# Moving part of layer 1's transposed-probability evacuation from VectorE to ScalarE in the tail, with later statistics for the last two tiles

A Trainium2 kernel in raw Bass, reviewed for correctness before it was run.

## The reference

~~~python
import numpy as np
import jax
import jax.numpy as jnp
def _softmax(x, axis=-1):
    return jax.nn.softmax(x, axis=axis)
def _gelu(x):
    return jax.nn.gelu(x, approximate=True)
def _silu(x):
    return jax.nn.silu(x)
def _sigmoid(x):
    return jax.nn.sigmoid(x)
def _layernorm(x, axis=-1, eps=1e-05):
    m = jnp.mean(x, axis=axis, keepdims=True)
    v = jnp.var(x, axis=axis, keepdims=True)
    return (x - m) / jnp.sqrt(v + eps)
def _scatter_add(tgt, idx, src, axis=0):
    return tgt.at[idx].add(src)
def _segment_sum(src, seg, n):
    return jax.ops.segment_sum(src, seg, n)
kernel_name = 'mk_cond_seq_d2_seqx_r4_2b03b8'
def setup_inputs(seed: int=0):
    np.random.seed(seed)
    _w = jnp.asarray
    def _rec_inputs():
        import jax
        import jax.numpy as jnp
        _rk = jax.random.key(seed)
        x = -0.0003929 + 0.9999 * jax.random.normal(jax.random.fold_in(_rk, 1), (32, 64, 512), jnp.float32)
        _lenS = 64 - jax.random.randint(jax.random.fold_in(_rk, 7), (32,), 0, max(1, 64 // 4) + 1, jnp.int32)
        _lenS2 = 64 - jax.random.randint(jax.random.fold_in(_rk, 8), (32,), 0, max(1, 64 // 4) + 1, jnp.int32)
        pos_BxS = jnp.broadcast_to(jnp.arange(64, dtype=jnp.int32), (32, 64))
        cond_2048 = 0.00782532 + 1.00527 * jax.random.normal(jax.random.fold_in(_rk, 12), (32, 512), jnp.float32)
        return (x, pos_BxS, cond_2048)
    x, pos_BxS, cond_2048 = _rec_inputs()
    def _L0_cond_setup():
        import jax, jax.numpy as jnp
        import numpy as np
        HIDDEN, NQ, NKV, HD, INTER = (512, 8, 1, 64, 2048)
        B, S = (4, 512)
        EPS = 1e-06
        ROPE_BASE = 10000.0
        def ada_rms(x, t, w, tw):
            n = x * jax.lax.rsqrt(jnp.mean(jnp.square(x), axis=-1, keepdims=True) + EPS)
            scale = t @ tw.T
            return n * (w * (1.0 + scale))[:, None, :]
        def apply_rope(x, pos_ids):
            half = HD // 2
            inv_freq = 1.0 / ROPE_BASE ** (jnp.arange(0, HD, 2, dtype=jnp.float32) / HD)
            ang = pos_ids.astype(jnp.float32)[:, :, None] * inv_freq
            cos = jnp.concatenate([jnp.cos(ang), jnp.cos(ang)], axis=-1)[:, None]
            sin = jnp.concatenate([jnp.sin(ang), jnp.sin(ang)], axis=-1)[:, None]
            x1, x2 = (x[..., :half], x[..., half:])
            rot = jnp.concatenate([-x2, x1], axis=-1)
            return x * cos + rot * sin
        key = jax.random.key(seed)
        ks = jax.random.split(key, 12)
        f32 = jnp.float32
        inp = {'x': jax.random.normal(ks[0], (B, S, HIDDEN), f32), 'pos_ids': jnp.broadcast_to(jnp.arange(S, dtype=jnp.int32), (B, S)), 'time_emb': jax.random.normal(ks[1], (B, HIDDEN), f32), 'ln1_w': jnp.ones((HIDDEN,), f32), 'ln1_tw': jax.random.normal(ks[2], (HIDDEN, HIDDEN), f32) * 0.02, 'ln2_w': jnp.ones((HIDDEN,), f32), 'ln2_tw': jax.random.normal(ks[3], (HIDDEN, HIDDEN), f32) * 0.02, 'Wq': jax.random.normal(ks[4], (NQ * HD, HIDDEN), f32) * 0.02, 'Wk': jax.random.normal(ks[5], (NKV * HD, HIDDEN), f32) * 0.02, 'Wv': jax.random.normal(ks[6], (NKV * HD, HIDDEN), f32) * 0.02, 'Wo': jax.random.normal(ks[7], (HIDDEN, NQ * HD), f32) * 0.02, 'Wg': jax.random.normal(ks[8], (INTER, HIDDEN), f32) * 0.02, 'Wu': jax.random.normal(ks[9], (INTER, HIDDEN), f32) * 0.02, 'Wd': jax.random.normal(ks[10], (HIDDEN, INTER), f32) * 0.02}
        return inp
    _L0_cond_all = _L0_cond_setup()
    _L0_cond_in = {k: v for k, v in _L0_cond_all.items() if k in ('ln1_w', 'ln1_tw', 'ln2_w', 'ln2_tw', 'Wq', 'Wk', 'Wv', 'Wo', 'Wg', 'Wu', 'Wd')}
    del _L0_cond_all
    def _L1_cond_setup():
        import jax, jax.numpy as jnp
        import numpy as np
        D_MODEL = 512
        N_HEADS = 16
        N_KV_HEADS = 4
        HEAD_DIM = D_MODEL // N_HEADS
        N_GROUPS = N_HEADS // N_KV_HEADS
        BLOCK_SIZE = 128
        WINDOW = 64
        GLOBAL_EVERY = 64
        LATENT = 128
        ROPE_THETA = 10000.0
        LN_EPS = 1e-05
        def _rope_tables(T, dtype):
            freqs = 1.0 / ROPE_THETA ** (jnp.arange(0, HEAD_DIM, 2, dtype=jnp.float32) / HEAD_DIM)
            emb = jnp.arange(T, dtype=jnp.float32)[:, None] * freqs[None, :]
            cos = jnp.concatenate([jnp.cos(emb), jnp.cos(emb)], axis=-1).astype(dtype)
            sin = jnp.concatenate([jnp.sin(emb), jnp.sin(emb)], axis=-1).astype(dtype)
            return (cos, sin)
        def _rotate_half(x):
            h = x.shape[-1] // 2
            return jnp.concatenate([-x[..., h:], x[..., :h]], axis=-1)
        def _sparse_mask(T):
            idx = jnp.arange(T)
            blk = idx // BLOCK_SIZE
            future_block = blk[None, :] > blk[:, None]
            outside_window = jnp.abs(idx[None, :] - idx[:, None]) > WINDOW
            global_visible = jnp.broadcast_to((idx % GLOBAL_EVERY == 0)[None, :], (T, T))
            return outside_window & ~global_visible | future_block
        key = jax.random.key(seed)
        ks = jax.random.split(key, 9)
        B, T = (2, 512)
        s = 0.02
        return {'x': jax.random.normal(ks[0], (B, T, D_MODEL), jnp.float32), 't_emb': jax.random.normal(ks[1], (B, D_MODEL), jnp.float32), 'W_ada': jax.random.normal(ks[2], (2 * D_MODEL, D_MODEL), jnp.float32) * s, 'b_ada': jnp.zeros((2 * D_MODEL,), jnp.float32), 'Wq': jax.random.normal(ks[3], (N_HEADS * HEAD_DIM, D_MODEL), jnp.float32) * s, 'Wkd': jax.random.normal(ks[4], (LATENT, D_MODEL), jnp.float32) * s, 'Wku': jax.random.normal(ks[5], (N_KV_HEADS * HEAD_DIM, LATENT), jnp.float32) * s, 'Wvu': jax.random.normal(ks[6], (N_KV_HEADS * HEAD_DIM, LATENT), jnp.float32) * s, 'Wo': jax.random.normal(ks[7], (D_MODEL, N_HEADS * HEAD_DIM), jnp.float32) * s}
    _L1_cond_all = _L1_cond_setup()
    _L1_cond_in = {k: v for k, v in _L1_cond_all.items() if k in ('W_ada', 'b_ada', 'Wq', 'Wkd', 'Wku', 'Wvu', 'Wo')}
    del _L1_cond_all
    return {'x': x, 'pos_BxS': pos_BxS, 'cond_2048': cond_2048, 'L0_cond_ln1_w': _L0_cond_in['ln1_w'], 'L0_cond_ln1_tw': _L0_cond_in['ln1_tw'], 'L0_cond_ln2_w': _L0_cond_in['ln2_w'], 'L0_cond_ln2_tw': _L0_cond_in['ln2_tw'], 'L0_cond_Wq': _L0_cond_in['Wq'], 'L0_cond_Wk': _L0_cond_in['Wk'], 'L0_cond_Wv': _L0_cond_in['Wv'], 'L0_cond_Wo': _L0_cond_in['Wo'], 'L0_cond_Wg': _L0_cond_in['Wg'], 'L0_cond_Wu': _L0_cond_in['Wu'], 'L0_cond_Wd': _L0_cond_in['Wd'], 'L1_cond_W_ada': _L1_cond_in['W_ada'], 'L1_cond_b_ada': _L1_cond_in['b_ada'], 'L1_cond_Wq': _L1_cond_in['Wq'], 'L1_cond_Wkd': _L1_cond_in['Wkd'], 'L1_cond_Wku': _L1_cond_in['Wku'], 'L1_cond_Wvu': _L1_cond_in['Wvu'], 'L1_cond_Wo': _L1_cond_in['Wo']}
def reference(x, pos_BxS, cond_2048, L0_cond_ln1_w, L0_cond_ln1_tw, L0_cond_ln2_w, L0_cond_ln2_tw, L0_cond_Wq, L0_cond_Wk, L0_cond_Wv, L0_cond_Wo, L0_cond_Wg, L0_cond_Wu, L0_cond_Wd, L1_cond_W_ada, L1_cond_b_ada, L1_cond_Wq, L1_cond_Wkd, L1_cond_Wku, L1_cond_Wvu, L1_cond_Wo):
    import jax
    import jax.numpy as jnp
    def _L0_cond_ref(x, pos_ids, time_emb, ln1_w, ln1_tw, ln2_w, ln2_tw, Wq, Wk, Wv, Wo, Wg, Wu, Wd):
        import jax, jax.numpy as jnp
        import numpy as np
        HIDDEN, NQ, NKV, HD, INTER = (512, 8, 1, 64, 2048)
        B, S = (4, 512)
        EPS = 1e-06
        ROPE_BASE = 10000.0
        def ada_rms(x, t, w, tw):
            n = x * jax.lax.rsqrt(jnp.mean(jnp.square(x), axis=-1, keepdims=True) + EPS)
            scale = t @ tw.T
            return n * (w * (1.0 + scale))[:, None, :]
        def apply_rope(x, pos_ids):
            half = HD // 2
            inv_freq = 1.0 / ROPE_BASE ** (jnp.arange(0, HD, 2, dtype=jnp.float32) / HD)
            ang = pos_ids.astype(jnp.float32)[:, :, None] * inv_freq
            cos = jnp.concatenate([jnp.cos(ang), jnp.cos(ang)], axis=-1)[:, None]
            sin = jnp.concatenate([jnp.sin(ang), jnp.sin(ang)], axis=-1)[:, None]
            x1, x2 = (x[..., :half], x[..., half:])
            rot = jnp.concatenate([-x2, x1], axis=-1)
            return x * cos + rot * sin
        b, s, _ = x.shape
        g = NQ // NKV
        res = x
        h = ada_rms(x, time_emb, ln1_w, ln1_tw)
        q = (h @ Wq.T).reshape(b, s, NQ, HD).transpose(0, 2, 1, 3)
        k = (h @ Wk.T).reshape(b, s, NKV, HD).transpose(0, 2, 1, 3)
        v = (h @ Wv.T).reshape(b, s, NKV, HD).transpose(0, 2, 1, 3)
        q = apply_rope(q, pos_ids)
        k = apply_rope(k, pos_ids)
        qg = q.reshape(b, NKV, g, s, HD)
        scores = jnp.einsum('bkgsd,bktd->bkgst', qg, k) / jnp.sqrt(jnp.float32(HD))
        attn = jax.nn.softmax(scores, axis=-1)
        ctx = jnp.einsum('bkgst,bktd->bkgsd', attn, v)
        ctx = ctx.reshape(b, NQ, s, HD).transpose(0, 2, 1, 3).reshape(b, s, NQ * HD)
        x = res + ctx @ Wo.T
        res = x
        h = ada_rms(x, time_emb, ln2_w, ln2_tw)
        mlp = jax.nn.silu(h @ Wg.T) * (h @ Wu.T) @ Wd.T
        return res + mlp
    def _L1_cond_ref(x, t_emb, W_ada, b_ada, Wq, Wkd, Wku, Wvu, Wo):
        import jax, jax.numpy as jnp
        import numpy as np
        D_MODEL = 512
        N_HEADS = 16
        N_KV_HEADS = 4
        HEAD_DIM = D_MODEL // N_HEADS
        N_GROUPS = N_HEADS // N_KV_HEADS
        BLOCK_SIZE = 128
        WINDOW = 64
        GLOBAL_EVERY = 64
        LATENT = 128
        ROPE_THETA = 10000.0
        LN_EPS = 1e-05
        def _rope_tables(T, dtype):
            freqs = 1.0 / ROPE_THETA ** (jnp.arange(0, HEAD_DIM, 2, dtype=jnp.float32) / HEAD_DIM)
            emb = jnp.arange(T, dtype=jnp.float32)[:, None] * freqs[None, :]
            cos = jnp.concatenate([jnp.cos(emb), jnp.cos(emb)], axis=-1).astype(dtype)
            sin = jnp.concatenate([jnp.sin(emb), jnp.sin(emb)], axis=-1).astype(dtype)
            return (cos, sin)
        def _rotate_half(x):
            h = x.shape[-1] // 2
            return jnp.concatenate([-x[..., h:], x[..., :h]], axis=-1)
        def _sparse_mask(T):
            idx = jnp.arange(T)
            blk = idx // BLOCK_SIZE
            future_block = blk[None, :] > blk[:, None]
            outside_window = jnp.abs(idx[None, :] - idx[:, None]) > WINDOW
            global_visible = jnp.broadcast_to((idx % GLOBAL_EVERY == 0)[None, :], (T, T))
            return outside_window & ~global_visible | future_block
        B, T, C = x.shape
        proj = t_emb @ W_ada.T + b_ada
        scale, shift = (proj[:, :C], proj[:, C:])
        mu = jnp.mean(x, axis=-1, keepdims=True)
        var = jnp.mean(jnp.square(x - mu), axis=-1, keepdims=True)
        h = (x - mu) * jax.lax.rsqrt(var + LN_EPS)
        h = h * (1.0 + scale[:, None, :]) + shift[:, None, :]
        q = (h @ Wq.T).reshape(B, T, N_HEADS, HEAD_DIM).transpose(0, 2, 1, 3)
        c_kv = h @ Wkd.T
        k = (c_kv @ Wku.T).reshape(B, T, N_KV_HEADS, HEAD_DIM).transpose(0, 2, 1, 3)
        v = (c_kv @ Wvu.T).reshape(B, T, N_KV_HEADS, HEAD_DIM).transpose(0, 2, 1, 3)
        cos, sin = _rope_tables(T, x.dtype)
        cos, sin = (cos[None, None], sin[None, None])
        q = q * cos + _rotate_half(q) * sin
        k = k * cos + _rotate_half(k) * sin
        k_exp = jnp.repeat(k, N_GROUPS, axis=1)
        v_exp = jnp.repeat(v, N_GROUPS, axis=1)
        mask = _sparse_mask(T)
        scores = jnp.einsum('bhtd,bhsd->bhts', q, k_exp) / jnp.sqrt(jnp.asarray(HEAD_DIM, x.dtype))
        scores = jnp.where(mask[None, None], jnp.asarray(-jnp.inf, x.dtype), scores)
        attn = jax.nn.softmax(scores, axis=-1)
        y = jnp.einsum('bhts,bhsd->bhtd', attn, v_exp)
        out = y.transpose(0, 2, 1, 3).reshape(B, T, C) @ Wo.T
        return x + out
    x = _L0_cond_ref(x, pos_BxS, cond_2048, L0_cond_ln1_w, L0_cond_ln1_tw, L0_cond_ln2_w, L0_cond_ln2_tw, L0_cond_Wq, L0_cond_Wk, L0_cond_Wv, L0_cond_Wo, L0_cond_Wg, L0_cond_Wu, L0_cond_Wd)
    x = _L1_cond_ref(x, cond_2048, L1_cond_W_ada, L1_cond_b_ada, L1_cond_Wq, L1_cond_Wkd, L1_cond_Wku, L1_cond_Wvu, L1_cond_Wo)
    return x
_drawn_inputs = setup_inputs
def setup_inputs(seed=0):
    import zlib
    import numpy as np
    out = dict(_drawn_inputs(seed))
    spreads = {'L0_cond_ln1_w': (1.0, 0.6), 'L0_cond_ln2_w': (1.0, 0.2), 'L1_cond_b_ada': (0.0, 0.8)}
    factors = {'L0_cond_ln1_tw': 4.042,
     'L0_cond_Wq': 6.386,
     'L0_cond_Wk': 6.358,
     'L1_cond_W_ada': 2.734,
     'L1_cond_Wq': 8.0,
     'L1_cond_Wku': 8.0}
    for name, (base, spread) in spreads.items():
        noise = np.random.default_rng([zlib.crc32(name.encode()), seed]).standard_normal(out[name].shape)
        drawn = base * np.exp(spread * noise) if base else spread * noise
        out[name] = jnp.asarray(drawn.astype(out[name].dtype))
    for name, factor in factors.items():
        out[name] = (out[name] * factor).astype(out[name].dtype)
    return out
~~~

## The kernel before

This version passed the check below.

Parts that the change does not touch are left out, as marked.

~~~python
from contextlib import ExitStack
import numpy as np
import concourse.bass as bass
from concourse import mybir
F32 = mybir.dt.float32
F32R = mybir.dt.float32r
I32 = mybir.dt.int32
ALU = mybir.AluOpType
ACT = mybir.ActivationFunctionType
AX_X = mybir.AxisListType.X
P = 128
S = 64
TB = 512
FILL0 = {s: (4, 4, 4) for s in range(5, 16)}
FILL1 = {-1: (4, 2, 2, 2, 2), 0: (4, 2, 4, 2, 0), **{u: (4, 2, 2, 2, 2) for u in range(1, 9)}}
HEAD, TAIL = 4, 9
RING = 3
W = 4
TURN_P0, TURN_Q0, TURN_X2 = HEAD + 1, HEAD + 2, HEAD
FIRST_WITH_Y = 12
PREP0 = {2: 0, 3: 1, 4: 2, 5: 3, 6: 4, 7: 5, 8: 6, 9: 7, 11: 8, 12: 9, 13: 10, 14: 11}
PREP1 = {-1: 12, 0: 13, 1: 14, 2: 15}
# ... lines 23 to 28 left out
def build(nc, x, xT, pos, condT, ln1_w, ln1_twT, ln2_w, ln2_twT, WqkvT, WoT, gu, WdT,
          adaT, b_ada, Wq1T, Wkd, wkvuT, Wo1T, invf, rope1, ident, out):
    D = WoT.shape[0]
    KT = D // P
    NTOK = x.shape[0]
    NT = NTOK // P
    NB = NTOK // S
    NG = gu.shape[0]
    NBLK = NTOK // TB
    TPB = TB // P
    NN = NG * NBLK
    NP = NN // 2
# ... lines 41 to 45 left out
    TWO_PI = 2 * np.pi
# ... lines 47 to 49 left out
    ROUND = 12582912.0
    with ExitStack() as ctx:
        def sb(name, shape, dt=F32, into=ctx):
            return into.enter_context(nc.sbuf_tensor(name, shape, dt))
        def sem(name):
            return ctx.enter_context(nc.semaphore(name))
# ... lines 56 to 72 left out
        (dq0, dq1, dp0, dp1, dx, dy) = [
            nc.dram_tensor("turned_" + n, [NT, P, cols], F32).ap()
# ... lines 75 to 77 left out
        ps = ctx.enter_context(nc.psum_tensor("ps", [P, 8, 512], F32))
        XB = (0, 1, 2, 3)
        BG, BU, BD = 4, 5, (6, 7)
        YB = (4, 5, 6, 7)
# ... lines 82 to 134 left out
        yc, ycl = sb("yc", [P, KT, P], F32R), sb("ycl", [P, KT, P], F32R)
        smx1 = sb("smx1", [P, 3, 4 * KT])
        (ld_pos, ld_cond, ld_lnw, ld_bada, ld_x0, ld_x1, ld_x2, ld_x2t, ld_idn, ld_wo, ld_x3, ld_x6, ld_ln2, ld_ada, ld_rope1,
         ld_w1) = [sem("ld_" + n) for n in "pos cond lnw bada x0 x1 x2 x2t idn wo x3 x6 ln2 ada rope1 w1".split()]
        ld_ln1 = [sem(f"ld_ln1_{m}") for m in range(KT)]
        ld_qkv = [sem(f"ld_qkv{k}") for k in range(KT)]
        ld_xt = [sem(f"ld_xt{i}") for i in range(2)]
        ld_gu = [sem(f"ld_gu{i}") for i in range(2)]
        ld_wd = [sem(f"ld_wd{i}") for i in range(2)]
        (a_tq, a_tp, a_tx, b_tq, b_tp, b_ty, st_q0, st_q1, st_p0, st_p1, st_x, st_y,
         ld_q0, ld_q1, ld_p0, ld_p1, ld_x2T, ld_yT) = [sem(n) for n in (
             "a_tq a_tp a_tx b_tq b_tp b_ty st_q0 st_q1 st_p0 st_p1 st_x st_y "
             "ld_q0 ld_q1 ld_p0 ld_p1 ld_x2T ld_yT").split()]
        ada_mm, ada_sb, ada_T, ada_done, zeroed = [sem(n) for n in "ada_mm ada_sb ada_T ada_done zeroed".split()]
        ang_step, ang_ready, rope_tab = sem("ang_step"), sem("ang_ready"), sem("rope_tab")
        w0h, w0l, w0ol = sem("w0h"), sem("w0l"), sem("w0ol")
        a_kr = sem("a_kr")
        w1h, w1l, w1f = sem("w1h"), sem("w1l"), sem("w1f")
        (a_ssq, a_ms, a_rstd, a_cs, a_hf, a_hh, a_hl, a_qkv, a_rope, a_v, a_qr, a_qkT, a_qT, a_kT,
         a_sc, a_max, a_ds, a_ex, a_sum, a_rec, a_p, a_pTr, a_pT, a_ctx, a_ch, a_cl, a_wo, a_x,
         a_ssq2, a_ms2, a_rstd2, a_xn2, a_x2T, a_gf, a_h2h, a_h2l) = [sem("a_" + n) for n in (
            "ssq ms rstd cs hf hh hl qkv rope v qr qkT qT kT sc max ds ex sum rec p pTr pT ctx ch cl "
            "wo x ssq2 ms2 rstd2 xn2 x2T gf h2h h2l").split()]
        (m_guh, m_gul, m_wdh, m_wdl, m_gate, m_up, m_sg, m_af, m_ah, m_al, m_down, m_x) = [
            sem("m_" + n) for n in "guh gul wdh wdl gate up sg af ah al down x".split()]
        (b_bn, b_mv, b_var, b_rstd, b_nb, b_xn, b_xT, b_yf, b_hh, b_hl, b_qkv, b_rope, b_qks,
         b_v, b_qkd, b_qkT, b_qka, b_qkb, b_sc, b_max, b_ds, b_ex,
         b_sum, b_rec, b_p, b_pTr, b_pTa, b_pTb, b_ctx, b_ch, b_cl, b_wo, b_out, b_st) = [
            sem("b_" + n) for n in (
            "bn mv var rstd nb xn xT yf hh hl qkv rope qks v qkd qkT qka qkb sc "
            "max ds ex sum rec p pTr pTa pTb ctx ch cl wo out st").split()]
        def bank(k):
            return ps[:, k, :]
        def qkv_banks(t):
            return BD if t == 1 else XB
        def by_feature(ap):
            return ap.rearrange("p (k n) -> p k n", k=KT)
        def by_block(ap):
            return ap.rearrange("p (k f q) -> p q k f", q=W, f=B32)
        def turned(tile, cols):
            return tile[:, 0:cols].rearrange("p (q k f) -> p q k f", q=W, f=B32)
        def words(ap):
            return ap.rearrange("p w k f -> p k w f")
        def in_words(ap):
            return ap.rearrange("p k (w f) -> p k w f", w=W)
        def by_word(ap):
            return ap.rearrange("p (w f) -> p w f", w=W)
        def by_entry(ap):
            return ap.rearrange("p k (b s) -> p k b s", b=2)
        def scale_of(tab, t):
            return tab[:, :, 2 * t:2 * t + 2].unsqueeze(3).broadcast_to([P, KT, 2, S])
        def in_layer(t):
            return 0 <= t < NT
        def down_bank(q, i):
            return (BG, BU)[i - 2] if q == NP - 1 and i >= 2 else BD[i % 2]
        def downs_before(n):
            return TPB * ((n - RING) // 2 + 1) if n >= RING else 0
        def ctx_bank(t, b):
            return (BG, BU)[b] if t <= HEAD else XB[2 + b]
        def from_entries(at, k):
            return ps[:, at:at + 2, 0:S * k].rearrange("p b (j q) -> p b j q", j=k)
        def entries(ap):
            return ap.rearrange("p j (b q) -> p b j q", b=2)
        def of_all(ap):
            return ap.rearrange("p k f -> p (k f)")
        def last_queries(b):
            return qkT1[:, :, :, :].rearrange("p w k f -> p (w k f)")[:, D // 2 * b:D // 2 * (b + 1)]
        def last_keys(b):
            return qkT1[:, :, :, :].rearrange("p w k f -> p (w k f)")[:, D + S * b:D + S * (b + 1)]
        def x2_bank(t):
            return BD[1]
        def turned_x(t):
            return gf if t == 2 else xt[t % 2]
        def wo_bank(t):
            return BD[0] if t < HEAD else XB[3]
        def banks1(t):
            return YB if t > TAIL and (t - TAIL) % 2 else XB
        def before1(t):
            return t - 1 if t <= TAIL else t - 2
        def last_ctx(h):
            return banks1(NT - 1)[0] if h else banks1(NT - 2)[2]
# ... lines 216 to 238 left out
        def _(sp):
# ... lines 240 to 327 left out
            def probs_back1(t):
                sp.wait_ge(st_p1, 16 * (t + 1))
                if t == 0:
                    sp.wait_ge(a_ctx, NT)
                    sp.wait_ge(a_wo, NT)
                wait(sp, b_ctx, t)
                back(pT1, dp1[t, :, :], ld_p1)
            def store(t):
                sp.wait_ge(b_out, t + 1)
                sp.dma_start(out[t * P:(t + 1) * P, :], xres[:, t, :]).then_inc(b_st, 16)
            def store_last(h):
                sp.wait_ge(b_out, NT + h)
                cols = slice(D // 2 * h, D // 2 * (h + 1))
                sp.dma_start(out[(NT - 1) * P:NT * P, cols], xres[:, NT - 1, cols]).then_inc(b_st, 16)
            sp.dma_start(condt[:, :, :], by_row(condT)).then_inc(ld_cond, 16)
            for k in range(KT):
# ... lines 344 to 426 left out
            for h in range(2):
                store_last(h)
            sp.wait_ge(b_st, 16 * (NT + 1))
        @block.gpsimd
        def _(pool):
# ... lines 432 to 499 left out
            pieces = mlp()
            def rstd1(t):
                pool.wait_ge(b_var, t + 1)
                inv_root(stat[:, 4, t:t + 1], b_rstd)
# ... lines 504 to 569 left out
                if s > HEAD and in_layer(s + 2):
                    low_h(s + 2)
                if s == NT - 2:
                    low_w1_queries()
                fill(pieces, f3)
                if s == NT - 1:
                    low_y(0)
                if s > HEAD and soon is not None:
                    rstd2(soon)
            for u in range(-1, NT):
                f1, f2, f3, f4, f5 = FILL1.get(u, (0,) * 5)
                ready, soon = PREP1.get(u), PREP1.get(u + 1)
                if u < TAIL:
                    rstd1(u + 2)
                fill(pieces, f1)
                if u <= TAIL:
                    rope_sum1(u + 1)
                if u == TAIL:
                    low_y(u + 2)
                    rstd1(u + 3)
                    rstd1(u + 4)
                    fill(pieces, 4)
                fill(pieces, f2 + f3)
                if soon is not None:
                    rstd2(soon)
                if u != TAIL and in_layer(u + 2):
                    low_y(u + 2)
                if u == TAIL + 1 or u == TAIL + 2:
                    rstd1(u + 4)
                fill(pieces, f4)
                if ready is not None:
                    low_h2(ready)
                if u == -1:
                    low_w1_out()
                fill(pieces, f5)
                if u == TAIL - 1:
                    rstd1(u + 3)
        @block.tensor
        def _(pe):
            def three(dst, lh, ll, rh, rl, start, stop):
                pe.matmul(dst, lh, rh, start=start, stop=False)
                pe.matmul(dst, ll, rh, start=False, stop=False)
                return pe.matmul(dst, lh, rl, start=False, stop=stop)
            def condition(k, moving, to_bank=BU):
                for g in range(4):
                    rows = slice(NB * g, NB * (g + 1))
                    to = ps[rows, to_bank, 0:P * moving.shape[1]].rearrange("p (h c) -> p h c", c=P)
                    mm = pe.matmul(to, condt[:, k, :], moving[:, :, g, :], start=(k == 0), stop=(k == KT - 1),
                                   tile_position=(0, NB * g))
                return mm
            def in_blocks(w, k):
                return w[:, k, :].rearrange("p (h g c) -> p h g c", g=4, c=P)
            def condition_T(n, parts, to_bank):
                pe.wait_ge(ada_sb, n)
                for h in range(parts):
                    mm = pe.transpose(ps[:, to_bank, P * h:P * (h + 1)], tq[:, P * h:P * (h + 1)], idn[:, :])
# ... lines 626 to 726 left out
            def project(t):
# ... lines 728 to 733 left out
                else:
                    pe.wait_ge(a_ds, min(t + 2, NT))
                for k in range(KT):
                    if t == 0 and k == KT - 1:
# ... lines 738 to 804 left out
            def y_T(t):
# ... lines 806 to 808 left out
                else:
                    pe.wait_ge(b_ch, t - 2)
                    pe.wait_ge(b_cl, t - 2)
                for k in range(KT):
                    mm = pe.transpose(ps[:, y_bank1(t), P * k:P * (k + 1)], yn[:, P * k:P * (k + 1)], idn[:, :])
                mm.then_inc(b_xT, 1)
            def qkv1(t):
# ... lines 816 to 823 left out
                if t >= TAIL + 2:
                    pe.wait_ge(b_out, max(t - 3, TAIL))
                if t == TAIL + 3:
                    pe.wait_ge(m_x, NP * TPB)
# ... lines 828 to 835 left out
            def qk_T1(t):
                pe.wait_ge(b_qks, min(t + 1, TAIL + 2))
                wait(pe, b_qkd, t - TAIL - 1)
                pe.wait_ge(b_v, t + 1)
                for g in range(4):
                    pe.transpose(ps[:, banks1(t)[0], P * g:P * (g + 1)], qkr1[:, P * g:P * (g + 1)], idn[:, :])
                pe.transpose(ps[:, banks1(t)[1], 0:P], qkr1[:, D:D + P], idn[:, :]).then_inc(b_qkT, 1)
            def scores1(t):
                if t <= TAIL:
                    pe.wait_ge(ld_q1, 16 * (t + 1))
                    pe.wait_ge(b_v, t + 1)
                    wait(pe, b_ch, t)
                    wait(pe, b_cl, t)
                else:
                    pe.wait_ge(b_qka, t - TAIL)
                    pe.wait_ge(b_qkb, t - TAIL)
                    pe.wait_ge(b_yf, min(t + 2, NT))
                if t <= TAIL + 1:
                    wait(pe, b_out, t - 1)
                if t == TAIL + 1:
                    pe.wait_ge(m_x, NP * TPB - 2)
# ... lines 857 to 861 left out
                    for b in range(2):
                        for m in range(2):
                            for j in range(KT):
                                r, o, n = slice(HD1 * j, HD1 * (j + 1)), slice(S * m, S * (m + 1)), 2 * h + b
                                if t < NT - 1:
                                    q = of_all(qkT1[r, 2 * b + h, 2 * m:2 * m + 2, :])
                                    k = qkT1[r, 2 * b:2 * b + 2, KT, :]
                                else:
                                    q = last_queries(b)[r, S * (2 * h + m):S * (2 * h + m + 1)]
                                    k = last_keys(b)[r, :]
                                mm = pe.matmul(ps[o, banks1(t)[j], S * n:S * (n + 1)], q, k, start=True, stop=True,
                                               tile_position=(HD1 * j, S * m))
                mm.then_inc(b_sc, 1)
            def p_T1(t):
                for j in range(KT):
                    pe.wait_ge(b_p, probs_of(t, j // 2))
                    for i in range(2):
                        mm = pe.transpose(ps[:, banks1(t)[2 + j // 2], 256 * (j % 2) + P * i:
                                             256 * (j % 2) + P * (i + 1)],
                                          ex1[:, j, 2 * i:2 * i + 2, :].rearrange("p g s -> p (g s)"), idn[:, :])
                    if j % 2:
                        mm.then_inc(b_pTr, 1)
            def context1(t):
                if t < TAIL:
                    pe.wait_ge(ld_p1, 16 * (t + 1))
                else:
                    pe.wait_ge(b_pTa, t - TAIL + 1)
                    pe.wait_ge(b_pTb, t - TAIL + 1)
                pe.wait_ge(b_v, t + 1)
                if t < TAIL:
                    wait(pe, b_out, t)
                for b in range(2):
                    for j in range(KT):
                        r = slice(S * b, S * (b + 1))
                        mm = pe.matmul(ps[HD1 * j:HD1 * (j + 1), banks1(t)[2 + b], 0:256], v1[t % 2][r, j, :],
                                       pT1[r, :, 2 * j:2 * j + 2, :],
                                       start=True, stop=True, tile_position=(S * b, HD1 * j))
                mm.then_inc(b_ctx, 1)
            def project1(t, between=None):
                if t == 0:
                    pe.wait_ge(w1l, 4)
                if t == TAIL - 1:
                    pe.wait_ge(b_ds, 2 * (TAIL + 1))
                pe.wait_ge(b_ch, t + 1)
                pe.wait_ge(b_cl, t + 1)
                if t < TAIL - 1:
                    pe.wait_ge(b_ds, 2 * (t + 2))
                elif TAIL <= t < NT - 3:
                    pe.wait_ge(b_ds, 2 * (t + 3))
                elif t == NT - 2:
                    pe.wait_ge(b_out, t - 1)
                high, low = yc_of(t)
                for k in range(KT):
                    mm = three(bank(wo_bank1(t)), high[:, k, :], low[:, k, :], woh[:, k, :], wol[:, k, :],
                               k == 0, k == KT - 1)
                    if between and k == KT - 2:
                        between()
                mm.then_inc(b_wo, 1)
            def p_T_last(h):
                pe.wait_ge(b_p, probs_of(NT - 1, h))
                for j in range(KT):
                    mm = pe.transpose(ps[:, banks1(NT - 1)[2 + h], P * j:P * (j + 1)],
                                      ex1[:, j, 2 * h:2 * h + 2, :].rearrange("p g s -> p (g s)"), idn[:, :])
                mm.then_inc(b_pTr, 1)
            def context_last(h):
                t = NT - 1
                if h == 0:
                    pe.wait_ge(b_pTa, t - TAIL + 1)
                    pe.wait_ge(b_v, t + 1)
                else:
                    pe.wait_ge(b_pTb, t - TAIL + 1)
                pe.wait_ge(b_ds, 2 * NT)
                for b in range(2):
                    for j in range(KT):
                        r = slice(S * b, S * (b + 1))
                        mm = pe.matmul(ps[HD1 * j:HD1 * (j + 1), last_ctx(h) + b, 0:P], v1[t % 2][r, j, :],
                                       pT1[r, :, 2 * j + h, :], start=True, stop=True,
                                       tile_position=(S * b, HD1 * j))
                mm.then_inc(b_ctx, 1)
            def project_last():
                half = lambda h: slice(D // 2 * h, D // 2 * (h + 1))
                pe.wait_ge(b_ch, NT)
                pe.wait_ge(b_out, NT - 2)
                for h in range(2):
                    for k in (0, 1):
                        for w in (woh, wol):
                            pe.matmul(last_out(h), yc[:, k, :], w[:, k, half(h)], start=k == 0 and w is woh, stop=False)
                pe.wait_ge(b_cl, NT)
                for h in range(2):
                    for k in (0, 1):
                        pe.matmul(last_out(h), ycl[:, k, :], woh[:, k, half(h)], start=False, stop=False)
                pe.wait_ge(b_ch, NT + 1)
                pe.wait_ge(b_cl, NT + 1)
                for h in range(2):
                    for k in (2, 3):
                        mm = three(last_out(h), yc[:, k, :], ycl[:, k, :], woh[:, k, half(h)], wol[:, k, half(h)],
                                   False, k == 3)
                    mm.then_inc(b_wo, 1)
            pe.wait_ge(zeroed, 1)
            keep_warm(4)
# ... lines 962 to 1051 left out
        def _(dve):
            dve.wait_ge(ld_pos, 32)
            dve.tensor_copy(posf[:, :], posi[:, :]).then_inc(ang_step, 1)
            NA = HD0 // 2
# ... lines 1056 to 1073 left out
            def angles_end():
                dve.wait_ge(ang_step, step)
                dve.tensor_scalar(red, red, float(np.float32(3.1415925)), -float(np.float32(3.1415925)),
                                  ALU.min, ALU.max).then_inc(ang_ready, 1)
                dve.wait_ge(ang_ready, 1)
                dve.scalar_tensor_tensor(out=angle, in0=red, scalar=-1.0, in1=red, op0=ALU.mult,
                                         op1=ALU.max).then_inc(ang_step, 1)
                dve.wait_ge(ang_step, step + 1)
                dve.tensor_scalar(angle, angle, -1.0, float(np.pi / 2), ALU.mult, ALU.add).then_inc(ang_ready, 1)
# ... lines 1083 to 1321 left out
            def softmax_scale1(t):
                dve.wait_ge(b_rec, t + 1)
                n = KT if t <= TAIL else KT // 2
                for j in range(0, KT, n):
                    e = ex1[:, j:j + n, :, :]
                    dve.tensor_tensor(e, e, max_view1(2)[:, j:j + n].unsqueeze(3).broadcast_to([P, n, 4, S]),
                                      ALU.mult).then_inc(b_p, 1)
            def turn_y(t):
                dve.wait_ge(b_xn, t + 1)
                wait(dve, st_y, 16 * t)
                dve.wait_ge(st_x, 16 * (min(t + FIRST_WITH_Y, NT) - TURN_X2))
                dve.transpose(turned(txy, D), by_block(yn[:, :])).then_inc(b_ty, 1)
            def turn_queries1(t):
# ... lines 1335 to 1339 left out
            def turn_probs1(t):
                dve.wait_ge(b_p, t + 1)
                if t == 0:
                    dve.wait_ge(st_p0, 16 * (NT - TURN_P0))
# ... lines 1344 to 1355 left out
            def probs_T1(t):
                dve.wait_ge(b_pTr, 2 * (t - TAIL + 1))
                wait(dve, b_ctx, t)
                dve.tensor_copy(words(pT1[:, :, KT:2 * KT, :]), in_words(by_feature(bank(banks1(t)[3])))
                                ).then_inc(b_pTb, 1)
            def low_ctx1(t):
                dve.wait_ge(b_ch, t + 1)
                wait(dve, b_wo, before_yc(t))
                if t == TAIL + 1:
                    dve.wait_ge(m_down, NP * TPB)
                high, low = yc_of(t)
                dve.tensor_tensor(entries(low[:, :, :]), from_entries(banks1(t)[2], KT), entries(high[:, :, :]),
                                  ALU.subtract).then_inc(b_cl, 1)
            def add_out(t):
                dve.wait_ge(b_wo, t + 1)
                dve.tensor_tensor(xres[:, t, :], bank(wo_bank1(t)), xres[:, t, :], ALU.add).then_inc(b_out, 1)
            def softmax_sub_last(h):
                dve.wait_ge(b_sc, NT)
                if h == 0:
                    dve.wait_ge(b_pTr, 2 * (NT - 1 - TAIL))
                g = slice(2 * h, 2 * h + 2)
                dve.tensor_reduce(max_view1(0)[:, :, g], sc_view1(NT - 1)[:, :, g], AX_X, ALU.max).then_inc(b_max, 1)
                dve.wait_ge(b_max, NT + h)
                dve.tensor_tensor(ex1[:, :, g, :], sc_view1(NT - 1)[:, :, g], max_view1(0)[:, :, g].unsqueeze(3)
                                  .broadcast_to([P, KT, 2, S]), ALU.subtract).then_inc(b_ds, 1)
            def softmax_norm_last(h):
                g = slice(2 * h, 2 * h + 2)
                dve.wait_ge(b_ex, 2 * NT - 1 + h)
                dve.tensor_reduce(max_view1(1)[:, :, g], ex1[:, :, g, :], AX_X, ALU.add).then_inc(b_sum, 1)
                dve.wait_ge(b_sum, 2 * NT - 1 + h)
                dve.reciprocal(max_view1(2)[:, :, g], max_view1(1)[:, :, g]).then_inc(b_rec, 1)
                dve.wait_ge(b_rec, NT + h)
                dve.tensor_tensor(ex1[:, :, g, :], ex1[:, :, g, :], max_view1(2)[:, :, g].unsqueeze(3)
                                  .broadcast_to([P, KT, 2, S]), ALU.mult).then_inc(b_p, 1)
            def low_ctx_last(h):
                k = slice(2 * h, 2 * h + 2)
                dve.wait_ge(b_ch, NT + h)
                if h == 0:
                    dve.wait_ge(b_wo, NT - 2)
                dve.tensor_tensor(entries(ycl[:, k, :]), from_entries(last_ctx(h), 2), entries(yc[:, k, :]),
                                  ALU.subtract).then_inc(b_cl, 1)
            def probs_T_last():
                dve.wait_ge(b_pTr, 2 * (NT - 1 - TAIL) + 2)
                dve.wait_ge(b_ctx, NT - 1)
                dve.tensor_copy(words(pT1[:, :, 1::2, :]), in_words(by_feature(bank(banks1(NT - 1)[3])))).then_inc(b_pTb, 1)
            def add_out_last(h):
                t, cols = NT - 1, slice(D // 2 * h, D // 2 * (h + 1))
                dve.wait_ge(b_wo, NT + h)
                dve.tensor_tensor(xres[:, t, cols], last_out(h), xres[:, t, cols],
                                  ALU.add).then_inc(b_out, 1)
            adaptive_scale(0, sc_ln1, BD[0])
            scale_h(0)
# ... lines 1408 to 1485 left out
            for u in range(-1, NT - 1):
# ... lines 1487 to 1505 left out
                if 0 <= u <= TAIL:
                    softmax_scale1(u)
                if 0 <= u < TAIL:
                    turn_probs1(u)
                if in_layer(u + 1):
                    rope_mul1(u + 1)
                if u == TAIL:
                    fill(pieces, 2)
                    stats1(u + 3)
                    stats1(u + 4)
                if u > TAIL:
                    rope_sum1(u + 1)
                    softmax_scale1(u)
                    keys1(u + 1)
                if u < TAIL:
                    turn_y(u + 2)
                if u == -1:
                    add_x(NT - 1)
                if 0 < u <= TAIL:
                    add_out(u - 1)
                if u == TAIL + 1:
                    fill(pieces, 1)
                if u > TAIL + 1:
                    add_out(u - 2)
                fill(pieces, f2)
                if u < TAIL:
                    turn_queries1(u + 1)
                if u > TAIL:
                    probs_T1(u)
                if u == TAIL + 1:
                    fill(pieces, 1)
                fill(pieces, f3)
                if u == TAIL:
                    keys1(u + 1)
                    probs_T1(u)
                if u == TAIL + 1 or u == TAIL + 2:
                    stats1(u + 4)
                if 0 <= u < TAIL:
                    low_ctx1(u)
                if ready is not None:
                    scale_h2(ready)
                if soon is not None:
                    mean_sq2(soon)
                fill(pieces, f4)
                if u < TAIL:
                    stats1(u + 3)
                fill(pieces, f5)
            softmax_sub_last(0)
            low_ctx1(NT - 2)
            softmax_sub_last(1)
            softmax_norm_last(0)
            softmax_norm_last(1)
            add_out(NT - 3)
            probs_T_last()
            low_ctx_last(0)
            low_ctx_last(1)
            add_out(NT - 2)
            add_out_last(0)
            add_out_last(1)
        @block.scalar
        def _(act):
            act.dma_start(posi[:, :], pos).then_inc(ld_pos, 16)
            act.dma_start(invt[:, :], invf).then_inc(ld_pos, 16)
            act.dma_start(idn[:, :], ident).then_inc(ld_idn, 16)
            act.dma_start(lnw[:, 0, :], ln1_w).then_inc(ld_lnw, 16)
            act.dma_start(lnw[:, 1, :], ln2_w).then_inc(ld_lnw, 16)
            def split_qkv(k):
                act.wait_ge(ld_qkv[k], 16)
                act.copy(wqh[:, k, 0:2 * QK0], wst[:, k, :]).then_inc(w0h, 1)
            def condition_copy(n, parts):
                wait(act, ada_T, n - 1)
                act.wait_ge(ada_mm, n)
                act.copy(tq[:, 0:P * parts], ps[:, BU if n < 3 else BD[1], 0:P * parts]).then_inc(ada_sb, 1)
            def rope_table(c):
                NA = HD0 // 2
                flat = lambda tile: (tile[:, :, :, :].rearrange("p c h d -> p (c h d)")[:, 0:NT * NA]
                                     .rearrange("p (t a) -> p t a", t=NT))
                act.wait_ge(ang_ready, c + 1)
                act.activation(cs0[:, :, 1 - c, :], flat(t1 if c else ex), ACT.Sin).then_inc(rope_tab, 1)
            def high_wo(i):
                act.wait_ge(ld_wo, 16)
                half = slice(KT // 2 * i, KT // 2 * (i + 1))
                act.copy(woh[:, half, :], wost[:, half, :]).then_inc(w0h, 1)
            def square(t):
                if t == 0:
# ... lines 1591 to 1602 left out
            def high_h(t):
                act.wait_ge(a_hf, t + 1)
                if t > 2:
                    act.wait_ge(a_qkv, t)
                act.copy(hh[:, :, :], turned_x(t)[:, :, :]).then_inc(a_hh, 1)
            def values(t):
                act.wait_ge(a_rope, t + 1)
# ... lines 1610 to 1612 left out
            def queries(t):
                act.wait_ge(a_qkT, t + 1)
                wait(act, a_sc, t)
                act.copy(words(qkT[:, :, 0:KT, :]), in_words(by_feature(bank(qkv_banks(t)[0])))).then_inc(a_qT, 1)
            def softmax_exp(t):
                act.wait_ge(a_ds, t + 1)
                act.activation(ex[:, :, :, :], ex[:, :, :, :], ACT.Exp, scale=float(HD0) ** -0.5
                               ).then_inc(a_ex, 1)
            def probs_T(t):
                act.wait_ge(a_pTr, t + 1)
                wait(act, a_ctx, t)
                act.copy(words(pT[:, :, :, :]), in_words(by_feature(bank(XB[2])))).then_inc(a_pT, 1)
            def high_ctx(t):
                act.wait_ge(a_ctx, t + 1)
                wait(act, a_wo, t)
                act.copy(entries(ch[:, :, :]), from_entries(ctx_bank(t, 0), KT)).then_inc(a_ch, 1)
            def square2(t):
                act.wait_ge(a_x, t + 1)
# ... lines 1631 to 1639 left out
            def high_h2(t):
# ... lines 1641 to 1648 left out
                at = slice(P * (t % TPB), P * (t % TPB + 1))
                act.copy(h2h[b % 2][:, :, at], gf[:, :, :]).then_inc(a_h2h, 1)
            def high_gu(n):
                i = n % 2
# ... lines 1653 to 1655 left out
                act.wait_ge(ld_gu[i], 16 * (n // 2 + 1))
                act.copy(guh[i][:, :], rgu[i][:, :]).then_inc(m_guh, 1)
            def high_wd(n):
                r = n % RING
# ... lines 1660 to 1662 left out
                act.wait_ge(ld_wd[n % 2], 16 * (n // 2 + 1))
                act.copy(wdh[r][:, :], rwd[n % 2][:, :]).then_inc(m_wdh, 1)
            def silu(n):
                act.wait_ge(m_gate, n + 1)
                wait(act, m_af, n)
                act.activation(sg[:, :], bank(BG), ACT.Silu).then_inc(m_sg, 1)
            def high_act(n):
                act.wait_ge(m_af, n + 1)
                wait(act, m_down, downs_before(n))
                wait(act, m_al, n - RING + 1)
                act.copy(ah[n % RING][:, :], af[:, :]).then_inc(m_ah, 1)
            def mlp():
                for p in range(NP):
# ... lines 1676 to 1703 left out
            def high_keys_values():
                act.wait_ge(w1f, 1)
                for c in range(2):
                    act.copy(w1_cols(wqh)[:, 2 * c:2 * c + 2, :, QQ1:QK1],
                             bank(XB[c]).rearrange("p (k c n) -> p k c n", k=2, c=2)).then_inc(w1h, 1)
            def high_w1_out():
                act.wait_ge(ld_w1, 64)
                act.wait_ge(a_wo, NT)
                act.copy(woh[:, :, :], w1st[:, :].rearrange("p (k n) -> p k n", k=KT)).then_inc(w1h, 1)
            def norm1(t):
                if t == 0:
# ... lines 1715 to 1740 left out
            def high_y(t):
                act.wait_ge(b_yf, t + 1)
                wait(act, b_qkv, t)
                act.copy(yh[:, :, :], yf[:, :, :]).then_inc(b_hh, 1)
            def values1(t):
                if t == 0:
                    act.wait_ge(a_rope, NT)
                act.wait_ge(b_rope, t + 1)
                wait(act, b_ctx, t - 1)
                at = banks1(t)[0]
                act.copy(v1[t % 2][:, :, :].rearrange("p (c j) d -> p c j d", c=2),
                         ps[:, at:at + 2, QQ1 + KK1:QK1].rearrange("p c (j d) -> p c j d", j=2)).then_inc(b_v, 1)
            def queries1(t):
                act.wait_ge(b_qkT, t - TAIL)
                wait(act, b_sc, t)
                from_bank = by_feature(bank(banks1(t)[0]))
                if t < NT - 1:
                    act.copy(words(qkT1[:, :, 0:KT, :]), in_words(from_bank)).then_inc(b_qka, 1)
                else:
                    act.copy(qkT1[:, :, :, :].rearrange("p w k f -> p (w k f)")[:, 0:D]
                             .rearrange("p (b j q) -> p b j q", b=2, j=KT), entries(from_bank)).then_inc(b_qka, 1)
            def softmax_exp1(t):
                for i in range(2):
                    act.wait_ge(b_ds, 2 * t + i + 1)
                    half = ex1[:, :, 2 * i:2 * i + 2, :] if t == NT - 1 else ex1[:, 2 * i:2 * i + 2, :, :]
                    act.activation(half, half, ACT.Exp, scale=float(HD1) ** -0.5).then_inc(b_ex, 1)
            def probs_T1(t):
                act.wait_ge(b_pTr, 2 * (t - TAIL) + 1)
                wait(act, b_ctx, t)
                act.copy(words(pT1[:, :, 0:KT, :]), in_words(by_feature(bank(banks1(t)[2])))).then_inc(b_pTa, 1)
            def high_ctx1(t):
                act.wait_ge(b_ctx, t + 1)
                wait(act, b_wo, before_yc(t))
                if t == TAIL + 1:
                    act.wait_ge(m_down, NP * TPB)
                act.copy(entries(yc_of(t)[0][:, :, :]), from_entries(banks1(t)[2], KT)).then_inc(b_ch, 1)
            def probs_T_last():
                act.wait_ge(b_pTr, 2 * (NT - 1 - TAIL) + 1)
                act.wait_ge(b_ctx, NT - 1)
                act.copy(words(pT1[:, :, 0::2, :]), in_words(by_feature(bank(banks1(NT - 1)[2])))).then_inc(b_pTa, 1)
            def high_ctx_last(h):
                k = slice(2 * h, 2 * h + 2)
                act.wait_ge(b_ctx, NT + h)
                if h == 0:
                    act.wait_ge(b_wo, NT - 2)
                act.copy(entries(yc[:, k, :]), from_entries(last_ctx(h), 2)).then_inc(b_ch, 1)
            act.wait_ge(zeroed, 2)
            act.activation(spare[:, :], minus_half[:, :], ACT.Sin)
            condition_copy(1, 1)
            split_qkv(0)
            rope_table(0)
            split_qkv(1)
            rope_table(1)
            square(0)
            split_qkv(2)
            split_qkv(3)
            square(1)
            high_h(2)
# ... lines 1799 to 1911 left out
def kernel(x, pos_BxS, cond_2048, L0_cond_ln1_w, L0_cond_ln1_tw, L0_cond_ln2_w, L0_cond_ln2_tw,
# ... lines 1913 to 1916 left out
    B, T, D = x.shape
# ... lines 1918 to 1952 left out
    args = [nc.dram_tensor(n, a.shape, mybir.dt.from_np(a.dtype), kind="ExternalInput").ap()
            for n, a in arrays.items()]
    out = nc.dram_tensor("out", (B * T, D), F32, kind="ExternalOutput").ap()
# ... lines 1956 to 1959 left out
~~~

## The change

In the tail of layer 1, VectorE is the busier engine, so for tiles 10 to 12 the change gives the second half of the PSUM-to-SBUF copy of the transposed probabilities to ScalarE, which already copies the first half. A new semaphore, `b_pTc`, counts those ScalarE copies, and TensorE's context step waits on it alongside a rebased `b_pTb`. The statistics and reciprocal roots of the last two tiles move one trip later on VectorE and GpSimd, to even out the load between trips.

~~~diff
--- before.py
+++ after.py
@@ -158,12 +158,12 @@
         (m_guh, m_gul, m_wdh, m_wdl, m_gate, m_up, m_sg, m_af, m_ah, m_al, m_down, m_x) = [
             sem("m_" + n) for n in "guh gul wdh wdl gate up sg af ah al down x".split()]
         (b_bn, b_mv, b_var, b_rstd, b_nb, b_xn, b_xT, b_yf, b_hh, b_hl, b_qkv, b_rope, b_qks,
          b_v, b_qkd, b_qkT, b_qka, b_qkb, b_sc, b_max, b_ds, b_ex,
-         b_sum, b_rec, b_p, b_pTr, b_pTa, b_pTb, b_ctx, b_ch, b_cl, b_wo, b_out, b_st) = [
+         b_sum, b_rec, b_p, b_pTr, b_pTa, b_pTb, b_pTc, b_ctx, b_ch, b_cl, b_wo, b_out, b_st) = [
             sem("b_" + n) for n in (
             "bn mv var rstd nb xn xT yf hh hl qkv rope qks v qkd qkT qka qkb sc "
-            "max ds ex sum rec p pTr pTa pTb ctx ch cl wo out st").split()]
+            "max ds ex sum rec p pTr pTa pTb pTc ctx ch cl wo out st").split()]
         def bank(k):
             return ps[:, k, :]
         def qkv_banks(t):
             return BD if t == 1 else XB
@@ -184,8 +184,10 @@
         def scale_of(tab, t):
             return tab[:, :, 2 * t:2 * t + 2].unsqueeze(3).broadcast_to([P, KT, 2, S])
         def in_layer(t):
             return 0 <= t < NT
+        def by_scalar(t):
+            return TAIL < t <= TAIL + 3
         def down_bank(q, i):
             return (BG, BU)[i - 2] if q == NP - 1 and i >= 2 else BD[i % 2]
         def downs_before(n):
             return TPB * ((n - RING) // 2 + 1) if n >= RING else 0
@@ -593,10 +595,10 @@
                 if soon is not None:
                     rstd2(soon)
                 if u != TAIL and in_layer(u + 2):
                     low_y(u + 2)
-                if u == TAIL + 1 or u == TAIL + 2:
-                    rstd1(u + 4)
+                if u == TAIL + 2 or u == TAIL + 3:
+                    rstd1(u + 3)
                 fill(pieces, f4)
                 if ready is not None:
                     low_h2(ready)
                 if u == -1:
@@ -885,9 +887,11 @@
                 if t < TAIL:
                     pe.wait_ge(ld_p1, 16 * (t + 1))
                 else:
                     pe.wait_ge(b_pTa, t - TAIL + 1)
-                    pe.wait_ge(b_pTb, t - TAIL + 1)
+                    pe.wait_ge(b_pTb, t - TAIL + 1 if t <= TAIL else max(1, t - TAIL - 2))
+                    if t > TAIL:
+                        pe.wait_ge(b_pTc, min(t - TAIL, 3))
                 pe.wait_ge(b_v, t + 1)
                 if t < TAIL:
                     wait(pe, b_out, t)
                 for b in range(2):
@@ -1529,18 +1533,18 @@
                     add_out(u - 2)
                 fill(pieces, f2)
                 if u < TAIL:
                     turn_queries1(u + 1)
-                if u > TAIL:
+                if u > TAIL and not by_scalar(u):
                     probs_T1(u)
                 if u == TAIL + 1:
                     fill(pieces, 1)
                 fill(pieces, f3)
                 if u == TAIL:
                     keys1(u + 1)
                     probs_T1(u)
-                if u == TAIL + 1 or u == TAIL + 2:
-                    stats1(u + 4)
+                if u == TAIL + 2 or u == TAIL + 3:
+                    stats1(u + 3)
                 if 0 <= u < TAIL:
                     low_ctx1(u)
                 if ready is not None:
                     scale_h2(ready)
@@ -1767,8 +1771,11 @@
             def probs_T1(t):
                 act.wait_ge(b_pTr, 2 * (t - TAIL) + 1)
                 wait(act, b_ctx, t)
                 act.copy(words(pT1[:, :, 0:KT, :]), in_words(by_feature(bank(banks1(t)[2])))).then_inc(b_pTa, 1)
+                if by_scalar(t):
+                    act.wait_ge(b_pTr, 2 * (t - TAIL) + 2)
+                    act.copy(words(pT1[:, :, KT:2 * KT, :]), in_words(by_feature(bank(banks1(t)[3])))).then_inc(b_pTc, 1)
             def high_ctx1(t):
                 act.wait_ge(b_ctx, t + 1)
                 wait(act, b_wo, before_yc(t))
                 if t == TAIL + 1:
~~~

## The check

The check is the build for the chip, then a run in the instruction-level simulator with its race detector on. The run must end, and the outputs must be finite and agree with the reference within bounds. The ways it can end:

A. it passes
B. a data race: two accesses to the same memory (SBUF, PSUM or DRAM) that nothing orders, a PSUM bank conflict among them
C. a semaphore race: a wait that different increments can meet, or an increment or clear that is not ordered with a wait and can change what the wait sees
D. deadlock or hang: instructions wait on each other for ever, whether the build finds the cycle, the simulator stops, or the run times out
E. NaN or inf turns up in an output or on the way
F. wrong values: finite, but they differ from the reference by more than the check allows
G. a read of memory that was never written or still holds another tile's data, or an access out of bounds
H. the build refuses the kernel: no space, an operand or instruction that the hardware rules do not allow, or a check of the builder such as low-precision accumulation
I. the chip stops the program with an error

## The review, before the run

Constants: NT = 16, TAIL = 9, and `by_scalar(t)` holds for t = 10, 11, 12.

**Counts of `b_pTb`.** VectorE's `probs_T1(u)` now runs at u = 9 (`if u == TAIL`) and, through `if u > TAIL and not by_scalar(u)`, at u = 13 and 14, because the loop is `range(-1, NT - 1)`. `probs_T_last` adds one more. The semaphore therefore reads 1 after tile 9, 2 after 13, 3 after 14 and 4 at the end. Before the change it reached 6 after tile 14 and 7 at the end.

The waits in `context1` are rebased correctly. Tile 9 asks for 1. Tiles 10 to 12 ask for `max(1, t - TAIL - 2)` = 1. Tile 13 asks for 2 and tile 14 for 3.

The other waiter is `context_last(1)`, which the diff does not touch. It still says `pe.wait_ge(b_pTb, t - TAIL + 1)` with `t = NT - 1`, which is 15 - 9 + 1 = 7. Only 4 increments exist, so this wait can never be met.

`context_last(1)` is really called. `context1` supplies 15 increments of `b_ctx` and `context_last(0)` the 16th, while `high_ctx_last(1)` waits for `NT + h` = 17. With TensorE stuck, ScalarE stops there. VectorE stops in `low_ctx_last(1)` on `b_ch` 17, and the sync engine stops on `b_out` in `store_last`. None of these can release TensorE.

**Counts of `b_pTc`.** ScalarE increments it at t = 10, 11, 12. The waits `min(t - TAIL, 3)` ask for 1, 2, 3, 3, 3. This is safe and has one producer.

**Counts of `b_pTa`.** One each for tiles 9 to 14 plus the last gives 7, so `context_last(0)` is satisfied. This sharpens the contrast with `b_pTb`.

**`pT1`, second half.** ScalarE's write at tile t follows `wait(act, b_ctx, t)`, so `context1(t - 1)` has finished reading. VectorE's write at tile 9 precedes ScalarE's at 10 through `b_pTb` 1 and `b_ctx` 10. ScalarE's write at 12 precedes VectorE's at 13 through `b_pTc` 3 and `b_ctx` 13. Safe.

**PSUM bank `banks1(t)[3]`.** ScalarE reads it after `2 * (t - TAIL) + 2` on `b_pTr`, so the transposes into it are done. `context1(t)` overwrites it only after `b_pTc`. ScalarE reads bank [2] while TensorE may still write [3]; these are different banks, as the Trainium skill's PSUM page requires. Safe.

**Lost ordering on VectorE.** Its skipped `probs_T1` used to wait on `b_pTr`, which also protected `ex1` from the next `softmax_sub1` while `p_T1` still read it. `softmax_sub_last(0)` carries its own `b_pTr` wait, and the unseen `softmax_sub1` probably does too. This is the main doubt about a race. TensorE still learns of VectorE's progress through `b_p`, `b_qkb`, `b_ds` and `b_out`.

**Moved statistics.** `stats1` for tiles 14 and 15 moves to u = 11 and 12, and `rstd1` moves to the same trips. The index changes from u + 4 to u + 3, so each tile still gets exactly one call, in order. GpSimd's `low_y(13)` precedes `rstd1(14)` at u = 11. This could make a cycle if ScalarE's unseen order placed `norm1(14)` before `high_y(13)`.

**Shapes and numerics.** The ScalarE copy uses the same views as the VectorE copy and writes the same tile. No numerics change. The change adds one more semaphore.

The place that deserves least trust is the `b_pTb` wait in `context_last(1)`: 7 required, 4 available.

Chances: A 2%, B 6%, C 1%, D 88%, E 0.5%, F 1%, G 0.5%, H 0.5%, I 0.5%.

Forecast: D

## The result

The version deadlocked.

~~~text
DeadlockException: Deadlock detected!
simulate(): machine quiescent with 10 timeline(s) still parked — deadlock:
  core 0 I-11038: parked on SemWait { wait: SyncWait { sync_type: semaphore, id: 240, ant_name: Some("b_ctx"), wait_mode: sem_ge_imm, wait_value: Some(17), wait_reg: None }, receive_overhead_ns: 8 }
  core 0 I-11042: parked on DeviceAcquire { device: Engine { engine: DVE, component: WAIT_STAGE }, role: OTHER, parts: DeviceParts { mask: 65535, mode: 0 } }
  core 0 I-11043: parked on DeviceAcquire { device: Engine { engine: Activation, component: WAIT_STAGE }, role: OTHER, parts: DeviceParts { mask: 65535, mode: 0 } }
  core 0 I-11053: parked on SemWait { wait: SyncWait { sync_type: semaphore, id: 96, ant_name: Some("barrier_Pool_Activation_PE_DVE_SP_gather"), wait_mode: sem_ge_imm, wait_value: Some(4), wait_reg: None }, receive_overhead_ns: 8 }
  core 0 I-703: parked on SemWait { wait: SyncWait { sync_type: semaphore, id: 244, ant_name: Some("b_out"), wait_mode: sem_ge_imm, wait_value: Some(15), wait_reg: None }, receive_overhead_ns: 0 }
  core 0 I-7156: parked on SemWait { wait: SyncWait { sync_type: semaphore, id: 238, ant_name: Some("b_pTb"), wait_mode: sem_ge_imm, wait_value: Some(7), wait_reg: None }, receive_overhead_ns: 12 }
  core 0 I-9344: parked on SemWait { wait: SyncWait { sync_type: semaphore, id: 241, ant_name: Some("b_ch"), wait_mode: sem_ge_imm, wait_value: Some(17), wait_reg: None }, receive_overhead_ns: 7 }
  core 0 I-9346: parked on DeviceAcquire { device: Engine { engine: DVE, component: WAIT_STAGE }, role: OTHER, parts: DeviceParts { mask: 65535, mode: 0 } }
  core 0 I-9348: parked on DeviceAcquire { device: Engine { engine: DVE, component: WAIT_STAGE }, role: OTHER, parts: DeviceParts { mask: 65535, mode: 0 } }
  core 0 I-9350: parked on DeviceAcquire { device: Engine { engine: DVE, component: WAIT_STAGE }, role: OTHER, parts: DeviceParts { mask: 65535, mode: 0 } }
  Core 0: PE is stuck at I-7156 (EventSemaphore, just before kernel.py:941): b_pTb (Sem238) is 4 and must be >= 7. Everything found on this core that adds to it has run; DVE I-9339 (TensorCopy, kernel.py:1404) is the last in program order.
  Core 0: PL is stuck at I-11053 (EventSemaphore, just after kernel.py:509): barrier_Pool_Activation_PE_DVE_SP_gather (Sem96) is 0 and must be >= 4. ACT I-11044 (Drain, just after kernel.py:1793) would add 1, but comes 2 instructions after I-11038, where ACT is stuck; 3 more instructions would add to it.
[cut]
~~~

## The repair

A later version passed the same check. Against the failing version:

~~~diff
--- before.py
+++ after.py
@@ -927,19 +927,19 @@
                     mm = pe.transpose(ps[:, banks1(NT - 1)[2 + h], P * j:P * (j + 1)],
                                       ex1[:, j, 2 * h:2 * h + 2, :].rearrange("p g s -> p (g s)"), idn[:, :])
                 mm.then_inc(b_pTr, 1)
             def context_last(h):
                 t = NT - 1
                 if h == 0:
                     pe.wait_ge(b_pTa, t - TAIL + 1)
                     pe.wait_ge(b_v, t + 1)
                 else:
-                    pe.wait_ge(b_pTb, t - TAIL + 1)
+                    pe.wait_ge(b_pTb, t - TAIL - 2)
                 pe.wait_ge(b_ds, 2 * NT)
                 for b in range(2):
                     for j in range(KT):
                         r = slice(S * b, S * (b + 1))
                         mm = pe.matmul(ps[HD1 * j:HD1 * (j + 1), last_ctx(h) + b, 0:P], v1[t % 2][r, j, :],
                                        pT1[r, :, 2 * j + h, :], start=True, stop=True,
                                        tile_position=(S * b, HD1 * j))
                 mm.then_inc(b_ctx, 1)
             def project_last():
~~~

## Why

The fault is a wait that still expects the old number of increments. The change takes three VectorE increments of `b_pTb` away and adjusts one of the two TensorE functions that wait on that semaphore.

Count the producers, with NT = 16 and TAIL = 9. `by_scalar(t)` returns `TAIL < t <= TAIL + 3`, so it holds for tiles 10, 11 and 12. The VectorE loop is `for u in range(-1, NT - 1)`, so u ends at 14.

- `if u == TAIL` runs `probs_T1(u)` for u = 9, which is one increment.
- `if u > TAIL and not by_scalar(u)` runs it for u = 13 and 14, which is two more.
- `probs_T_last` after the loop is the fourth and last.

Before the change, u = 10, 11 and 12 also incremented it and the total was 7. The ScalarE copies that replace them increment `b_pTc`, not `b_pTb`.

Count the waits. In `context1` the new expression asks for 1 at tiles 9 to 12, 2 at tile 13 and 3 at tile 14, and all of these can be met. `context_last(1)` kept `pe.wait_ge(b_pTb, t - TAIL + 1)` with `t = NT - 1`, and so asks for 15 - 9 + 1 = 7. The tool prints this pair: "b_pTb (Sem238) is 4 and must be >= 7". It adds that everything found on the core that adds to it has run.

The other engines follow, in code order.

- On TensorE the wait stands before the matmuls of `context_last(1)`, the last of which gives the 17th increment of `b_ctx`.
- On ScalarE `high_ctx_last(1)` waits for `NT + h` = 17 on `b_ctx`, ahead of the copy that would give the 17th `b_ch`.
- On VectorE `probs_T_last` comes before `low_ctx_last(0)` and `low_ctx_last(1)`, so its increment is already spent. `low_ctx_last(1)` waits for 17 on `b_ch`, and `add_out(NT - 2)` comes after it.
- `add_out(NT - 2)` would give the 15th `b_out`. The sync engine is parked on `b_out` 15, the value that `store` asks for with t = 14.
- GpSimd is parked on a barrier that reads 0 of 4. The tool names a ScalarE Drain behind that engine's stuck instruction as one of the increments it lacks.

So this is not a circle of engines that hold each other. TensorE waits for increments that no instruction will give, and the rest wait on TensorE.

The repair is one line: `context_last(1)` now asks for `t - TAIL - 2`, which is 4. It cures the fault and does not merely silence the check. VectorE is the only producer of `b_pTb` and works in order, so 4 is reached only after the copy in `probs_T_last`. That copy writes `pT1[:, :, 1::2, :]`, and with h = 1 the matmuls read `pT1[r, :, 2 * j + h, :]`, which are those entries. The wait therefore still orders the read after the write.

No further wait on `b_pTc` is needed there. `probs_T_last` first waits for 15 on `b_ctx`, by which time `context1` has met its `b_pTc` waits.

The `b_pTc` semaphore, the ScalarE copies, the rebased waits in `context1` and the moved `stats1` and `rstd1` calls stay as they were in the version that passed. They are no part of the deadlock beyond the three increments taken away. The runs do not show whether the change makes the kernel faster.

## On a chip

The fault would hang a chip too, because by the code's own counts nothing can raise `b_pTb` from 4 to 7. The Trainium skill's page "Debugging Trainium Hangs" lists unsatisfiable semaphore waits among the causes of kernel hangs, reported as an execution timeout; no run on a chip is shown.

## The review in hindsight

The review was right. The deciding step was to count every `b_pTb` producer after the change (9, 13, 14 and the last, so 4) and then look for waiters outside the diff, where `context_last` asks for 15 - 9 + 1 = 7. It predicted the two numbers that the tool printed, and the stops on `b_ctx` 17 and `b_ch` 17.

One detail was off. The review said that the sync engine stops "on `b_out` in `store_last`". `store_last` asks for `NT + h`, 16 or 17, while the tool shows the engine parked on 15, which is what `store` asks for with t = 14. The VectorE order shows it: `add_out(NT - 2)` comes after `low_ctx_last(1)`, so `b_out` stops at 14.

The doubts it left open, an `ex1` race through the skipped waits and a cycle through the moved statistics, did not appear in the repaired version's run.

## What to carry to other kernels

When work moves from one engine to another and the moved work signals a different semaphore, recount the old semaphore's total and search for every wait on it, the special functions for the last tile included. A wait value such as `t - TAIL + 1` assumes one increment per trip from TAIL on, and it goes stale as soon as some of those trips stop incrementing. After rebasing a wait, check that the new value is reached only after the copy whose data the waiter reads.
